# A change to a kernel

A Trainium2 kernel in raw Bass for eight cores. Each change is traced through the code before it is run; then its result is given, and at the end why.

## The inputs

From the reference program:

~~~python
kernel_name = 'mk_seq_postln_d2_jaxref_r8_5086c0'
~~~

The reference program's inputs, by name, type and shape, before any split over the cores:

~~~text
L0_attn_x: float32 [16, 256, 128]
L0_attn_log_A: float32 [128, 32]
L0_attn_B_w: float32 [32, 128]
L0_attn_B_b: float32 [32]
L0_attn_C_w: float32 [32, 128]
L0_attn_C_b: float32 [32]
L0_attn_D_skip: float32 [128]
L0_attn_dt_w: float32 [128, 128]
L0_attn_dt_b: float32 [128]
L0_ffn_w_freq_real: float32 [128, 128]
L0_ffn_w_freq_imag: float32 [128, 128]
L0_ffn_bias: float32 [128]
L1_attn_xk: float32 [4, 128, 128]
L1_attn_xv: float32 [4, 128, 128]
L1_attn_time_decay: float32 [128, 1]
L1_attn_time_first: float32 [128, 1]
L1_attn_time_mix_k: float32 [1, 1, 128]
L1_attn_time_mix_v: float32 [1, 1, 128]
L1_attn_time_mix_r: float32 [1, 1, 128]
L1_attn_Wk: float32 [128, 128]
L1_attn_Wv: float32 [128, 128]
L1_attn_Wr: float32 [128, 128]
L1_attn_Wo: float32 [128, 128]
L1_ffn_w_gate: float32 [352, 128]
L1_ffn_w_up: float32 [352, 128]
L1_ffn_w_down: float32 [128, 352]
~~~

## The kernel

This version passes the check below. Parts that the changes do not touch are left out, as marked.

~~~python
from contextlib import ExitStack
import numpy as np
import concourse.bass as bass
from concourse import mybir
F32 = mybir.dt.float32
BF16 = mybir.dt.bfloat16
ALU = mybir.AluOpType
ACT = mybir.ActivationFunctionType
AX = mybir.AxisListType
CORES = 8
P = 128
BATCH, SEQ = 16, 256
NSEQ = BATCH // CORES
T = NSEQ * SEQ
NT = T // P
TPS = SEQ // P
NST = 32
DL = P // NST
NG = P // DL
QD = P // 32
FF = 352
FCH = [(0, 128), (128, 128), (256, 96)]
NFT = len(FCH)
QB = 16
WGU = 2 * NFT * P
WQN = WGU + FF
LN_EPS = 1e-5
LN_SCALE = P ** -0.5
LN_SHIFT = (LN_EPS / P) ** 0.5
K_CLAMP, K_EPS = 60.0, 1e-8
X_STEPS = 7
SQ_SCALE = (2.0 ** 22 / 6.0) ** 0.5
SQ_BASE = 171.0 * 2.0 ** 15
TIE_DOWN = 1.0 + 2.0 ** -22
VEC_QUOTIENTS = (3,)
W_HALF, W_QUARTER = WQN // 2, WQN // 4
W_GRIDS = {7: 0, 8: 1, 13: 2, 15: 3}
W_SUMS = {14: 0, 16: 1, 17: 2, 18: 3}
W_DIFFS = {19: 0, 24: 1, 26: 2, 28: 3}
(V_DTB, V_BB, V_CB, V_D, V_DECAY, V_FIRST, V_MK, V_MV, V_MR, V_BIAS, V_LOGA) = range(11)
NV = V_LOGA + NG
F_DT = NV
F_ID4 = F_DT + P
F_S0 = F_ID4 + 32
F_BC = F_S0 + QD * DL
F_X = F_BC + 2 * NST
F_RED = F_X + T
F_ID = F_RED + 60
F_END = F_ID + P
F_SECOND = F_X + SEQ
(W_FR, W_FI, W_COS, W_SIN, W_NSIN, W_K, W_V, W_R, W_O, W_CEN, W_G) = range(11)
NW = W_CEN + 1
(C_LAM0, C_FIRST, C_LAM, C_EPS, C_D1, C_1MK, C_1MV, C_1MR) = range(8)
NGL = NG // QD
NF, NM = 2, 6
NB, NH = 4, 8
ITEMS = [((g, g + 1), s) for s in range(NSEQ) for g in range(0, NG, 2)]
NI = len(ITEMS)
N0 = NI // NSEQ
BATCHES = [[i, i + 1] for i in range(0, NI - 2, 2)] + [[NI - 2], [NI - 1]]
BATCH_OF = [b for b, items in enumerate(BATCHES) for _ in items]
B0 = BATCH_OF[N0 - 1] + 1
RED_LAG = 5
VEC_READS = (NI - 1,)
READ_COUNT = [sum(j not in VEC_READS for j in range(i + 1)) for i in range(NI)]
READ_COUNT_V = [sum(j in VEC_READS for j in range(i + 1)) for i in range(NI)]
DT_BANK, U_BANK = (0, 1), (2, 3, 4)
Y_BANK = (5, 6)
NU_BANK = len(U_BANK)
Z_BANK, B_BC, C_BC = 1, 7, 4
DT_HALF, U_HALF = Y_BANK
PREP_BANK = 7
UNITS = [(0, 0, TPS)] + [(1, t, 1) for t in range(TPS)]
NU = len(UNITS)
TILES_TO = [s * TPS + t0 + n for s, t0, n in UNITS]
UNIT_OF = [u for u, (_, _, n) in enumerate(UNITS) for _ in range(n)]
A_BANK, B_BANK = (7, 0, 2), (4, 1, 3)
V_BANK = (Y_BANK[0], Y_BANK[1], Y_BANK[0])
WG_BANK, WU_BANK, WD_BANK = B_BANK[1], B_BANK[2], A_BANK[0]
G_BANK, UP_BANK = (7, 4, 0, 2), (5, 6, 1, 3)
LAST_CHUNK_BANK = UP_BANK[0]
def build(nc, first_in, mats, wq_in, out):
    with ExitStack() as ctx:
        def sb(name, shape, dt=F32):
            return ctx.enter_context(nc.sbuf_tensor(name, shape, dt))
        def sem(name):
            return ctx.enter_context(nc.semaphore(name))
        def sems(name, n=NU):
            return [sem(f"{name}{i}") for i in range(n)]
        first = sb("first", [P, F_END])
# ... lines 91 to 94 left out
        mat = sb("mat", [P, NW + 1, P])
        wq = sb("wq", [P, WQN])
        idle = sb("idle", [P, T], BF16)
        cst = sb("cst", [P, 8])
# ... lines 99 to 115 left out
        wdT = sb("wdT", [P, len(FCH), P])
        wn = sb("wn", [P, WQN])
        wgrid = sb("wgrid", [P, WQN], BF16)
        base = sb("base", [P, 1])
        wam = sb("wam", [P, WQN // QB])
# ... lines 121 to 134 left out
        def both(name, shape, dt=F32):
            return [sb(f"{name}{s}", shape, dt) for s in range(NSEQ)]
# ... lines 137 to 164 left out
        def tiles(name, shape, dt=F32):
            return [sb(f"{name}{t}", shape, dt) for t in range(NT)]
        hg = tiles("hg", [P, FF])
        hv = tiles("hv", [P, FF])
# ... lines 169 to 172 left out
        hri = tiles("hri", [P, FF // QB])
        hqT = tiles("hqT", [P, len(FCH) * P])
        ss4 = tiles("ss4", [P, 1])
        rs4 = tiles("rs4", [P, 1])
        yo = tiles("yo", [P, P])
        bank = [ctx.enter_context(nc.psum_tensor(f"bank{i}", [P, T], F32)) for i in range(8)]
# ... lines 179 to 181 left out
        p_prep = sem("tensor_prep")
        sel_v = sem("selectors_vector"); selp_g = sem("selectors_by_part"); bc_g = sem("bc_weights_repeated"); sel_g = sem("selectors_gpsimd"); w_steps = sem("weight_quant_vector"); w_pool = sem("weight_quant_gpsimd")
        w_grid = sem("weight_grid"); base_ok = sem("grid_base")
        z_mm = sem("dt_product"); b_mm = sem("b_product"); c_mm = sem("c_product")
# ... lines 186 to 194 left out
        y_sb = sem("y_out"); l1_mm = sem("centred_product")
        sq1 = sem("norm1_squares"); rs1 = sem("norm1_rstd"); zc_ok = sem("fourier_rows")
        sq2 = sem("norm2_squares"); rs2 = sem("norm2_rstd"); x2_ok = sem("x2_rows")
        x2_tr = sem("x2_transposed"); x2T_ok = sem("x2_transposed_out")
        k_mm = sem("key_product"); v_mm = sem("value_product"); r_mm = sem("gate_product")
        k_min = sem("key_clamped"); kc_ok = sem("key_exp"); kce_ok = sem("key_first")
        kv_ok = sem("key_value"); kve_ok = sem("key_value_first"); sk_ok = sem("key_scan")
        skv_ok = sem("key_value_scan"); wk_ok = sem("denominator"); wkv_ok = sem("numerator"); wkv0_ok = sem("numerator_vector"); o10_ok = sem("gated_numerator_vector")
        rec_ok = sem("denominator_inverse"); rec_half = sem("denominator_inverse_half"); th_ok = sem("gate_tanh"); o1_ok = sem("gated_numerator")
        oT_ok = sem("time_mix"); z3_mm = sem("time_mix_rows")
        sq3 = sem("norm3_squares"); rs3 = sem("norm3_rstd"); x3_ok = sem("x3_rows")
        xq_v = sems("x_quant_vector", NSEQ); xg_ok = sems("x_grid", NSEQ); hgrid_ok = sems("h_grid", NT); xq_tr = sem("x_quant_transposed"); xqT_ok = sem("x_quant_out")
        gu_mm = sems("gate_up", NT); hg_ok = sems("silu", NT); h_v = sems("h_quant_vector", NT)
        h_q = sems("h_quotient", NT); h_s = sems("h_scaled_back", NT); h_tr = sems("h_transposed", NT); hqT_ok = sems("h_transposed_out", NT)
        z4_mm = sems("ffn_rows", NT); sq4 = sems("norm4_squares", NT); rs4_ok = sems("norm4_rstd", NT)
        yo_ok = sems("out_rows", NT)
        def blocks(a):
            return a.rearrange("p (b e) -> p b e", e=QB)
        def spread(s):
            return s.unsqueeze(2).to_broadcast([P, s.shape[1], QB])
        def seqs(a):
            return a.rearrange("p (s t) -> p s t", s=NSEQ)
        def tile(a, i):
            return a[:, i * P:(i + 1) * P]
        def cols(u):
            _, t0, n = UNITS[u]
            return slice(t0 * P, (t0 + n) * P)
        def tiles_of(u):
            _, t0, n = UNITS[u]
            return range(t0, t0 + n)
        def seq_cols(s):
            return slice(s * SEQ, (s + 1) * SEQ)
        def slots(a, i):
            return a[:, seq_cols(ITEMS[i][1])].unsqueeze(1).to_broadcast([P, 2, SEQ])
        def x_quotient(s):
            return bank[B_BANK[s]][:, 0:SEQ]
        def h_on_grid(t):
            return bank[UP_BANK[t]][:, 0:FF]
        def h_quotient(t):
            return h_on_grid(t) if t in VEC_QUOTIENTS else hn[t][:, :]
        block = ctx.enter_context(nc.Block())
        prepared = {}
        @block.sync
        def _(sp):
# ... lines 239 to 242 left out
            for s in range(NSEQ):
                for j, (dt_done, u_done, n) in enumerate(((hi_dt, hi_u, 1), (hi_dt, hi_u, 2), (lo_dt, lo_u, 2))):
                    sp.wait_ge(dt_done, 2 * s + n)
                    sp.wait_ge(u_done, 2 * s + n)
                    for q in range(QD):
                        sp.dma_start(du3[32 * j:32 * j + 32, :, q, seq_cols(s)],
                                     part[32 * q:32 * q + 32, :, j, seq_cols(s)]).then_inc(moved, 16)
            for t in range(NT):
                sp.wait_ge(yo_ok[t], 1)
                sp.dma_start(out[t * P:(t + 1) * P, :], yo[t][:, :]).then_inc(s_out, 16)
            sp.wait_ge(s_out, 16 * NT)
        @block.gpsimd
        def _(pool):
# ... lines 256 to 275 left out
            def lowest(s):
                c = seq_cols(s)
                for k, (hi, lo) in enumerate(((hi_dt, lo_dt), (hi_u, lo_u))):
                    pool.wait_ge(hi, 2 * s + 2)
                    pool.wait_ge(lo, 2 * s + 1)
                    nc.gpsimd.tensor_tensor(part[:, k, 2, c], rest[:, k, c], part[:, k, 1, c], ALU.subtract).then_inc(lo, 1)
            lowest(0)
            pool.wait_ge(c_ok, 1)
            def second_rest():
                c = seq_cols(1)
                for k, (whole, hi, lo) in enumerate(((dtt, hi_dt, lo_dt), (uu, hi_u, lo_u))):
                    pool.wait_ge(hi, 3)
                    nc.gpsimd.tensor_tensor(rest[:, k, c], whole[:, c], part[:, k, 0, c], ALU.subtract).then_inc(lo, 1)
            def second_dt_u():
                c = seq_cols(1)
                pool.wait_ge(sp_pos, 2)
                pool.wait_ge(sp_abs, 6)
                nc.gpsimd.tensor_tensor(dtt[:, c], pos[:, c], neg[:, c], ALU.add).then_inc(dt_ok, 1)
                pool.wait_ge(dt_ok, 2)
                pool.wait_ge(s_second, 16)
                nc.gpsimd.tensor_tensor(uu[:, c], dtt[:, c], xt[:, c], ALU.mult).then_inc(u_ok, 1)
            def read(i):
                if i == N0:
                    pool.wait_ge(c_ok, 2)
                pool.wait_ge(state_ok, i + 1)
                if i >= NH:
                    pool.wait_ge(red_ok, BATCH_OF[i - NH] + 1)
                nc.gpsimd.tensor_tensor(seqs(pp[i % NH][:, :]), seqs(hh[i % NH][:, :]), slots(crep, i),
                                        ALU.mult).then_inc(read_g, 1)
            def rsqrt(i, u, squares, done):
                s, t0, n = UNITS[u]
                w = slice(t0, t0 + n)
                pool.wait_ge(squares, TILES_TO[u])
                nc.gpsimd.tensor_tensor(rstd[s][:, i, w], ss[s][:, i, w], nhalf[:, w], ALU.pow).then_inc(done, 1)
            def numerator(u):
                s, c = UNITS[u][0], cols(u)
                pool.wait_ge(kve_ok, u + 1)
                pool.wait_ge(skv_ok, u + 1)
                nc.gpsimd.tensor_tensor(wkv[s][:, c], kve[s][:, c], skv[s][:, c], ALU.add).then_inc(wkv_ok, 1)
            def gated(u):
                s, c = UNITS[u][0], cols(u)
                pool.wait_ge(wkv_ok, u)
                pool.wait_ge(th_ok, 2 * u + 2)
                nc.gpsimd.tensor_tensor(o1[s][:, c], th[s][:, c], wkv[s][:, c], ALU.mult).then_inc(o1_ok, 1)
            def normalise_h(t):
                pool.wait_ge(h_v[t], 4)
                nc.gpsimd.tensor_tensor(blocks(hn[t][:, :]), blocks(hv[t][:, :]), spread(hri[t][:, :]),
                                        ALU.mult).then_inc(h_q[t], 1)
            def requantise_h(t):
                pool.wait_ge(h_v[t], 6)
                nc.gpsimd.tensor_tensor(blocks(hv[t][:, :]), blocks(hn[t][:, :]), spread(hsc[t][:, :]),
                                        ALU.mult).then_inc(h_s[t], 1)
            def weights_on_grid(q):
                c = slice(q * W_QUARTER, (q + 1) * W_QUARTER)
                pool.wait_ge(w_grid, 3 + q // 2)
                nc.gpsimd.tensor_tensor(wn[:, c], wn[:, c], wgrid[:, c], ALU.add).then_inc(w_pool, 1)
            def weights_rounded(q):
                c = slice(q * W_QUARTER, (q + 1) * W_QUARTER)
                pool.wait_ge(w_pool, 2 + q)
                nc.gpsimd.tensor_tensor(wn[:, c], wgrid[:, c], wn[:, c], ALU.subtract).then_inc(w_pool, 1)
            def back_on_scales(begin, end):
                c, b = slice(begin, end), slice(begin // QB, end // QB)
                pool.wait_ge(w_pool, 9)
                nc.gpsimd.tensor_tensor(blocks(wq[:, c]), blocks(wn[:, c]), spread(wsc[:, b]), ALU.mult).then_inc(w_pool, 1)
            def rsqrt4(t):
                pool.wait_ge(sq4[t], 1)
                nc.gpsimd.tensor_tensor(rs4[t][:, :], ss4[t][:, :], nhalf[:, 0:1], ALU.pow).then_inc(rs4_ok[t], 1)
            for i in range(NI):
                if i not in VEC_READS:
                    read(i)
                if i == 2:
                    pool.wait_ge(w_steps, 3)
                    nc.gpsimd.tensor_tensor(blocks(wn[:, :]), blocks(wq[:, :]), spread(wri[:, :]), ALU.mult).then_inc(w_pool, 1)
                if i == 4:
                    second_dt_u()
                if i == 6:
                    second_rest()
                if i == 8:
                    lowest(1)
                if i in W_SUMS:
                    weights_on_grid(W_SUMS[i])
                if i in W_DIFFS:
                    weights_rounded(W_DIFFS[i])
                if i == N0 + 4:
                    rsqrt(0, 0, sq1, rs1)
                if i == N0 + 6:
                    rsqrt(1, 0, sq2, rs2)
            back_on_scales(0, WGU)
            back_on_scales(WGU, WQN)
            rsqrt(0, 1, sq1, rs1)
            rsqrt(0, 2, sq1, rs1)
            rsqrt(1, 1, sq2, rs2)
            rsqrt(1, 2, sq2, rs2)
            numerator(1)
            rsqrt(2, 0, sq3, rs3)
            gated(1)
            numerator(2)
            gated(2)
            rsqrt(2, 1, sq3, rs3)
            rsqrt(2, 2, sq3, rs3)
            normalise_h(0)
# ... lines 377 to 380 left out
            requantise_h(2)
            for t in range(NT):
                rsqrt4(t)
        @block.scalar
        def _(act):
            def step(ins, name):
                prepared[name] = len(prepared) + 1
                ins.then_inc(a_prep, 1)
# ... lines 389 to 391 left out
            def softplus(s):
                c = seq_cols(s)
                z = bank[PREP_BANK if s else Z_BANK][:, 0:SEQ]
                act.wait_ge(z_mm, s + 1)
                nc.scalar.activation(neg[:, c], z, ACT.Abs, bias=vec[:, V_DTB:V_DTB + 1]).then_inc(sp_abs, 1)
                act.wait_ge(sp_abs, 3 * s + 1)
                nc.scalar.activation(neg[:, c], neg[:, c], ACT.Exp, scale=-1.0).then_inc(sp_abs, 1)
                act.wait_ge(sp_abs, 3 * s + 2)
                nc.scalar.activation(neg[:, c], neg[:, c], ACT.Ln, bias=1.0).then_inc(sp_abs, 1)
            softplus(0)
            act.wait_ge(a_prep, prepared['minus A'])
            step(nc.scalar.activation(asc[:, :], asc[:, :], ACT.Copy, scale=-1.0), 'A')
            def decay(i):
                act.wait_ge(dt_sp, i + 1)
                if i >= NB:
                    act.wait_ge(state_ok, i - NB + 1)
                a, dt = seqs(av[i % NB][:, :]), seqs(bank[DT_BANK[i % 2]][:, :])
                for k, g in enumerate(ITEMS[i][0]):
                    ins = nc.scalar.activation(a[:, k, 1:SEQ], dt[:, k, 1:SEQ], ACT.Exp, scale=asc[:, g:g + 1])
                ins.then_inc(decay_ok, 1)
            def decay_first():
                g0, g1 = ITEMS[0][0]
                act.wait_ge(half_dt, 1)
                nc.scalar.activation(av[0][:, 1:SEQ], bank[DT_BANK[0]][:, 1:SEQ], ACT.Exp,
                                     scale=asc[:, g0:g0 + 1]).then_inc(half_decay, 1)
                act.wait_ge(dt_sp, 1)
                nc.scalar.activation(av[0][:, SEQ + 1:T], bank[DT_HALF][:, 1:SEQ], ACT.Exp,
                                     scale=asc[:, g1:g1 + 1]).then_inc(decay_ok, 1)
            def split_high(s):
                c = seq_cols(s)
                act.wait_ge(dt_ok, s + 1)
                nc.scalar.activation(part[:, 0, 0, c], dtt[:, c], ACT.Copy).then_inc(hi_dt, 1)
                act.wait_ge(u_ok, s + 1)
                nc.scalar.activation(part[:, 1, 0, c], uu[:, c], ACT.Copy).then_inc(hi_u, 1)
            def split_middle(s):
                c = seq_cols(s)
                act.wait_ge(lo_dt, 2 * s + 1)
                nc.scalar.activation(part[:, 0, 1, c], rest[:, 0, c], ACT.Copy).then_inc(hi_dt, 1)
                act.wait_ge(lo_u, 2 * s + 1)
                nc.scalar.activation(part[:, 1, 1, c], rest[:, 1, c], ACT.Copy).then_inc(hi_u, 1)
            def first_c():
                act.wait_ge(c_mm, 1)
                nc.scalar.activation(crep[:, seq_cols(0)], bank[C_BC][:, 0:SEQ], ACT.Identity,
                                     bias=vec[:, V_CB:V_CB + 1]).then_inc(c_ok, 1)
            def second_b_c():
                c = seq_cols(1)
                act.wait_ge(c_mm, 2)
                nc.scalar.activation(brep[:, c], bank[PREP_BANK][:, 0:SEQ], ACT.Identity,
                                     bias=vec[:, V_BB:V_BB + 1]).then_inc(b_ok, 1)
                nc.scalar.activation(crep[:, c], bank[PREP_BANK][:, SEQ:T], ACT.Identity,
                                     bias=vec[:, V_CB:V_CB + 1]).then_inc(c_ok, 1)
# ... lines 443 to 486 left out
            def weights_grid(step_no):
                h = step_no % 2
                c = slice(h * W_HALF, (h + 1) * W_HALF)
                if step_no < 2:
                    act.wait_ge(w_pool, 1)
                    nc.scalar.activation(wgrid[:, c], wn[:, c], ACT.Square, scale=SQ_SCALE).then_inc(w_grid, 1)
                else:
                    act.wait_ge(w_grid, 1 + h)
                    act.wait_ge(base_ok, 1)
                    nc.scalar.activation(wgrid[:, c], wgrid[:, c], ACT.Identity, bias=base[:, :]).then_inc(w_grid, 1)
            def gate_weights():
                act.wait_ge(p_prep, 5)
                step(nc.scalar.activation(wgT[:, :], bank[WG_BANK][:, 0:FF], ACT.Copy, scale=TIE_DOWN ** -2), 'wgT')
            def up_weights():
                act.wait_ge(p_prep, 6)
                step(nc.scalar.activation(wuT[:, :], bank[WU_BANK][:, 0:FF], ACT.Copy, scale=TIE_DOWN ** -2), 'wuT')
            def down_weights():
                act.wait_ge(p_prep, 7)
                for j, (_, n) in enumerate(FCH):
                    step(nc.scalar.activation(wdT[0:n, j, :], bank[WD_BANK][0:n, j * P:(j + 1) * P], ACT.Copy,
                                              scale=TIE_DOWN ** -2), f'wdT {j}')
            def y_out(u):
                s, c = UNITS[u][0], cols(u)
                act.wait_ge(red_ok, (B0, len(BATCHES))[s])
                nc.scalar.activation(yT[s][:, c], bank[Y_BANK[s]][:, c], ACT.Copy).then_inc(y_sb, 1)
            def squares(i, u, src, done):
                s = UNITS[u][0]
                for k, t in enumerate(tiles_of(u)):
                    nc.scalar.activation(squared[:, i, s, t, :], src(k, t), ACT.Square, scale=LN_SCALE, bias=shift[:, :],
                                         accum_out=ss[s][:, i, t:t + 1]).then_inc(done, 1)
            def squares1(u):
                act.wait_ge(l1_mm, u + 1)
                squares(0, u, lambda k, t: bank[A_BANK[u]][:, 2 * k * P:(2 * k + 1) * P], sq1)
            def squares2(u):
                act.wait_ge(zc_ok, TILES_TO[u])
                squares(1, u, lambda k, t: zc[UNITS[u][0]][:, t, :], sq2)
            def x2_rows(u):
                s = UNITS[u][0]
                act.wait_ge(rs2, u + 1)
                for t in tiles_of(u):
                    nc.scalar.activation(x2[s][:, t, :], zc[s][:, t, :], ACT.Copy, scale=rstd[s][:, 1, t:t + 1]).then_inc(x2_ok, 1)
            def x2_out(u):
                s, c = UNITS[u][0], cols(u)
                act.wait_ge(x2_tr, u + 1)
                nc.scalar.activation(x2T[s][:, c.start + 1:c.stop + 1], bank[A_BANK[u]][:, 0:c.stop - c.start],
                                     ACT.Copy).then_inc(x2T_ok, 1)
            def key(u):
                s, c = UNITS[u][0], cols(u)
                act.wait_ge(k_min, u + 1)
                nc.scalar.activation(kc[s][:, c], kc[s][:, c], ACT.Exp).then_inc(kc_ok, 1)
            def key_first(u):
                s, c = UNITS[u][0], cols(u)
                act.wait_ge(kc_ok, u + 1)
                nc.scalar.activation(kce[s][:, c], kc[s][:, c], ACT.Identity, bias=cst[:, C_EPS:C_EPS + 1],
                                     scale=cst[:, C_FIRST:C_FIRST + 1]).then_inc(kce_ok, 1)
            def gate(u):
                s, c = UNITS[u][0], cols(u)
                act.wait_ge(r_mm, u + 1)
                nc.scalar.activation(th[s][:, c], bank[B_BANK[u]][:, 0:c.stop - c.start], ACT.Tanh, scale=0.5).then_inc(th_ok, 1)
                act.wait_ge(th_ok, 2 * u + 1)
                nc.scalar.activation(th[s][:, c], th[s][:, c], ACT.Identity, bias=1.0).then_inc(th_ok, 1)
            def key_value_first(u):
                s, c = UNITS[u][0], cols(u)
                act.wait_ge(kv_ok, u + 1)
                nc.scalar.activation(kve[s][:, c], kv[s][:, c], ACT.Copy, scale=cst[:, C_FIRST:C_FIRST + 1]).then_inc(kve_ok, 1)
            def squares3(u):
                act.wait_ge(z3_mm, u + 1)
                squares(2, u, lambda k, t: tile(bank[A_BANK[u]][:, :], k), sq3)
            def x3_rows(u):
                s = UNITS[u][0]
                act.wait_ge(rs3, u + 1)
                for k, t in enumerate(tiles_of(u)):
                    nc.scalar.activation(tile(x3[s][:, :], t), tile(bank[A_BANK[u]][:, :], k), ACT.Copy,
                                         scale=rstd[s][:, 2, t:t + 1]).then_inc(x3_ok, 1)
            def x_grid(s):
                act.wait_ge(xq_v[s], 4)
                nc.scalar.activation(xg[s][:, :], x_quotient(s), ACT.Square, scale=SQ_SCALE).then_inc(xg_ok[s], 1)
            def h_grid(t):
                act.wait_ge(h_q[t], 1)
                nc.scalar.activation(hgrid[t][:, :], h_quotient(t), ACT.Square, scale=SQ_SCALE).then_inc(hgrid_ok[t], 1)
            def xq_out(s):
                act.wait_ge(xq_tr, s + 1)
                nc.scalar.activation(xqT[s][:, :], bank[B_BANK[s]][:, SEQ:T], ACT.Copy).then_inc(xqT_ok, 1)
            def silu(t):
                act.wait_ge(gu_mm[t], 1)
                nc.scalar.activation(hg[t][:, :], bank[G_BANK[t]][:, 0:FF], ACT.Silu).then_inc(hg_ok[t], 1)
            def h_out(t):
                act.wait_ge(h_tr[t], 1)
                nc.scalar.activation(hqT[t][:, 0:2 * P], bank[UP_BANK[t]][:, 0:2 * P], ACT.Copy).then_inc(hqT_ok[t], 1)
                if t < NT - 1:
                    nc.scalar.activation(hqT[t][0:96, 2 * P:3 * P], bank[UP_BANK[t]][0:96, 2 * P:3 * P], ACT.Copy).then_inc(hqT_ok[t], 1)
            def squares4(t):
                s, i = divmod(t, TPS)
                act.wait_ge(z4_mm[t], 1)
                nc.scalar.activation(squared[:, 3, s, i, :], bank[G_BANK[t]][:, 0:P], ACT.Square, scale=LN_SCALE, bias=shift[:, :],
                                     accum_out=ss4[t][:, :]).then_inc(sq4[t], 1)
            def out_rows(t):
                act.wait_ge(rs4_ok[t], 1)
                nc.scalar.activation(yo[t][:, :], bank[G_BANK[t]][:, 0:P], ACT.Copy, scale=rs4[t][:, :]).then_inc(yo_ok[t], 1)
            act.wait_ge(shift_ok, 1)
            split_high(0)
            act.wait_ge(a_prep, prepared['A'])
            for i in range(NI):
# ... lines 590 to 601 left out
                prep(i)
                if i in W_GRIDS:
                    weights_grid(W_GRIDS[i])
                if i == N0 + 4:
                    y_out(0)
                if i == N0 + 5:
                    squares1(0)
                if i == N0 + 9:
                    squares2(0)
                if i == N0 + 10:
                    x2_rows(0)
            x2_out(0)
            gate(0)
            key(0)
            y_out(1)
            y_out(2)
            key_first(0)
            squares1(1)
            squares1(2)
            key_value_first(0)
            gate_weights()
            up_weights()
            squares2(1)
            squares2(2)
            down_weights()
            x2_rows(1)
            x2_out(1)
            x2_rows(2)
            key(1)
            x2_out(2)
            key_first(1)
            key_value_first(1)
            squares3(0)
            gate(1)
            key(2)
            key_first(2)
            key_value_first(2)
            gate(2)
            x3_rows(0)
            squares3(1)
            x3_rows(1)
# ... lines 643 to 670 left out
        def _(dve):
# ... lines 672 to 676 left out
            def positive(s):
                c = seq_cols(s)
                dve.wait_ge(sp_abs, 3 * s + 1)
                nc.vector.tensor_scalar(pos[:, c], bank[PREP_BANK if s else Z_BANK][:, 0:SEQ], vec[:, V_DTB:V_DTB + 1], 0.0,
                                        ALU.add, ALU.max).then_inc(sp_pos, 1)
            def first_b():
                c = seq_cols(0)
                dve.wait_ge(b_mm, 1)
                nc.vector.tensor_scalar(brep[:, c], bank[B_BC][:, 0:SEQ], vec[:, V_BB:V_BB + 1], None,
                                        ALU.add).then_inc(b_ok, 1)
            def first_rest(k, whole, hi, lo):
                c = seq_cols(0)
                dve.wait_ge(hi, 1)
                nc.vector.tensor_tensor(rest[:, k, c], whole[:, c], part[:, k, 0, c], ALU.subtract).then_inc(lo, 1)
            def first_dt_u():
                c = seq_cols(0)
                dve.wait_ge(sp_pos, 1)
                dve.wait_ge(sp_abs, 3)
                nc.vector.tensor_tensor(dtt[:, c], pos[:, c], neg[:, c], ALU.add).then_inc(dt_ok, 1)
                dve.wait_ge(dt_ok, 1)
                nc.vector.tensor_tensor(uu[:, c], dtt[:, c], xt[:, c], ALU.mult).then_inc(u_ok, 1)
            def weight_scales():
                dve.wait_ge(s_wq, 16)
                nc.vector.tensor_reduce(wam[:, :], blocks(wq[:, :]), AX.X, ALU.max,
                                        apply_absolute_value=True).then_inc(w_steps, 1)
                dve.wait_ge(w_steps, 1)
                nc.vector.tensor_scalar(wsc[:, :], wam[:, :], TIE_DOWN / 6.0, TIE_DOWN * 1e-12, ALU.mult, ALU.max).then_inc(w_steps, 1)
                dve.wait_ge(w_steps, 2)
                nc.vector.reciprocal(wri[:, :], wsc[:, :]).then_inc(w_steps, 1)
# ... lines 706 to 709 left out
            def item_first():
                c = seq_cols(0)
                dve.wait_ge(b_ok, 1)
                dve.wait_ge(half_u, 1)
                half = bank[U_BANK[0]][:, 0:SEQ]
                nc.vector.tensor_tensor(half, half, brep[:, c], ALU.mult).then_inc(half_drive, 1)
                dve.wait_ge(half_drive, 1)
                dve.wait_ge(half_decay, 1)
                nc.vector.tensor_tensor_scan(hh[0][:, 0:SEQ], av[0][:, 0:SEQ], half, 0.0, ALU.mult, ALU.add).then_inc(half_state, 1)
                first_rest(1, uu, hi_u, lo_u)
                dve.wait_ge(u_sp, 1)
                half = bank[U_HALF][:, 0:SEQ]
                nc.vector.tensor_tensor(half, half, brep[:, c], ALU.mult).then_inc(drive_ok, 1)
                dve.wait_ge(drive_ok, 1)
                dve.wait_ge(decay_ok, 1)
                nc.vector.tensor_tensor_scan(hh[0][:, SEQ:T], av[0][:, SEQ:T], half, 0.0, ALU.mult, ALU.add).then_inc(state_ok, 1)
            def drive(i):
                if i == N0:
                    dve.wait_ge(b_ok, 2)
                dve.wait_ge(u_sp, i + 1)
                driven = seqs(bank[U_BANK[i % NU_BANK]][:, :])
                nc.vector.tensor_tensor(driven, driven, slots(brep, i), ALU.mult).then_inc(drive_ok, 1)
            def scan(i):
                dve.wait_ge(drive_ok, i + 1)
                dve.wait_ge(decay_ok, i + 1)
                if i >= NH:
                    dve.wait_ge(read_g, READ_COUNT[i - NH])
                nc.vector.tensor_tensor_scan(hh[i % NH][:, :], av[i % NB][:, :], bank[U_BANK[i % NU_BANK]][:, :], 0.0,
                                             ALU.mult, ALU.add).then_inc(state_ok, 1)
            def read(i):
                dve.wait_ge(state_ok, i + 1)
                dve.wait_ge(c_ok, 1 if i < N0 else 2)
                if i >= NH:
                    dve.wait_ge(red_ok, BATCH_OF[i - NH] + 1)
                nc.vector.tensor_tensor(seqs(pp[i % NH][:, :]), seqs(hh[i % NH][:, :]), slots(crep, i),
                                        ALU.mult).then_inc(read_v, 1)
            def fourier_rows(u):
                s = UNITS[u][0]
                dve.wait_ge(rs1, u + 1)
                for k, t in enumerate(tiles_of(u)):
                    nc.vector.scalar_tensor_tensor(zc[s][:, t, :], bank[A_BANK[u]][:, (2 * k + 1) * P:(2 * k + 2) * P],
                                                   rstd[s][:, 0, t:t + 1], cb_rep[:, :], ALU.mult, ALU.add).then_inc(zc_ok, 1)
            def clamp(u):
                s, c = UNITS[u][0], cols(u)
                dve.wait_ge(k_mm, u + 1)
                nc.vector.tensor_scalar(kc[s][:, c], bank[A_BANK[u]][:, 0:c.stop - c.start], K_CLAMP, None,
                                        ALU.min).then_inc(k_min, 1)
            def decayed_sum(u, total, values, done):
                s, c = UNITS[u][0], cols(u)
                start = 0.0
                if c.start:
                    dve.wait_ge(done, u)
                    start = total[s][:, c.start:c.start + 1]
                nc.vector.tensor_tensor_scan(total[s][:, c.start + 1:c.stop + 1], lam_row[:, c], values[s][:, c], start,
                                             ALU.mult, ALU.add).then_inc(done, 1)
            def key_scan(u):
                dve.wait_ge(kc_ok, u + 1)
                decayed_sum(u, sk, kc, sk_ok)
            def key_value(u):
                s, c = UNITS[u][0], cols(u)
                dve.wait_ge(kc_ok, u + 1)
                dve.wait_ge(v_mm, u + 1)
                nc.vector.tensor_tensor(kv[s][:, c], kc[s][:, c], bank[V_BANK[u]][:, 0:c.stop - c.start],
                                        ALU.mult).then_inc(kv_ok, 1)
            def key_value_scan(u):
                dve.wait_ge(kv_ok, u + 1)
                decayed_sum(u, skv, kv, skv_ok)
            def denominator(u):
                s, c = UNITS[u][0], cols(u)
                dve.wait_ge(kce_ok, u + 1)
                dve.wait_ge(sk_ok, u + 1)
                nc.vector.tensor_tensor(wk[s][:, c], kce[s][:, c], sk[s][:, c], ALU.add).then_inc(wk_ok, 1)
            def first_half_inverse():
                dve.wait_ge(wk_ok, 1)
                nc.vector.reciprocal(rec[0][:, 0:P], wk[0][:, 0:P]).then_inc(rec_half, 1)
            def inverse(u):
                s, c = UNITS[u][0], cols(u) if u else slice(P, SEQ)
                dve.wait_ge(wk_ok, u + 1)
                nc.vector.reciprocal(rec[s][:, c], wk[s][:, c]).then_inc(rec_ok, 1)
            def first_numerator():
                dve.wait_ge(kve_ok, 1)
                dve.wait_ge(skv_ok, 1)
                nc.vector.tensor_tensor(wkv[0][:, :], kve[0][:, :], skv[0][:, 0:SEQ], ALU.add).then_inc(wkv0_ok, 1)
            def first_gated():
                dve.wait_ge(wkv0_ok, 1)
                dve.wait_ge(th_ok, 2)
                nc.vector.tensor_tensor(o1[0][:, :], th[0][:, :], wkv[0][:, :], ALU.mult).then_inc(o10_ok, 1)
            def time_mix(u):
                s, c = UNITS[u][0], cols(u)
                dve.wait_ge(rec_ok, u + 1)
                if u == 0:
                    dve.wait_ge(rec_half, 1)
                    dve.wait_ge(o10_ok, 1)
                else:
                    dve.wait_ge(o1_ok, u)
                nc.vector.tensor_tensor(oT[s][:, c], o1[s][:, c], rec[s][:, c], ALU.mult).then_inc(oT_ok, 1)
            def quantise_x(s, begin, end):
                c, b = slice(0, SEQ), slice(0, SEQ // QB)
                for step in range(begin, end):
                    if step == 0:
                        dve.wait_ge(x3_ok, (s + 1) * TPS)
                    else:
                        dve.wait_ge(xq_v[s], step)
                    if step == 0:
# ... lines 814 to 829 left out
            def hidden(t, begin, end):
                for step in range(begin, end):
                    if step == 0:
                        dve.wait_ge(hg_ok[t], 1)
                        ins = nc.vector.tensor_tensor(hv[t][:, :], hg[t][:, :], bank[UP_BANK[t]][:, 0:FF], ALU.mult)
                    else:
                        dve.wait_ge(h_v[t], step)
                    if step == 1:
# ... lines 838 to 844 left out
            def quotient_h(t):
                dve.wait_ge(h_v[t], 4)
                nc.vector.tensor_tensor(blocks(h_quotient(t)), blocks(hv[t][:, :]), spread(hri[t][:, :]),
                                        ALU.mult).then_inc(h_q[t], 1)
            def round_h(t):
                dve.wait_ge(hgrid_ok[t], 1)
                nc.vector.scalar_tensor_tensor(h_on_grid(t), hgrid[t][:, :], SQ_BASE, h_quotient(t), ALU.add,
                                               ALU.add).then_inc(h_v[t], 1)
                dve.wait_ge(h_v[t], 5)
                nc.vector.scalar_tensor_tensor(hn[t][:, :], hgrid[t][:, :], SQ_BASE, h_on_grid(t), ALU.add,
                                               ALU.subtract).then_inc(h_v[t], 1)
            def rescale_h(t):
                dve.wait_ge(h_v[t], 6)
                nc.vector.tensor_tensor(blocks(hv[t][:, :]), blocks(hn[t][:, :]), spread(hsc[t][:, :]),
                                        ALU.mult).then_inc(h_s[t], 1)
            def last_h_out(t):
                dve.wait_ge(h_tr[t], 1)
                nc.vector.tensor_copy(hqT[t][0:96, 2 * P:3 * P], bank[LAST_CHUNK_BANK][0:96, 2 * P:3 * P]).then_inc(hqT_ok[t], 1)
            dve.wait_ge(g_prep, 2 + 3 * NSEQ + NB)
            item_first()
            weight_scales()
            drive(1)
            for i in range(1, NI):
                if i + 1 < NI:
                    drive(i + 1)
                scan(i)
                if i - 1 in VEC_READS:
                    read(i - 1)
                if i == 4:
                    positive(1)
                if i == NI - 1:
                    if i in VEC_READS:
                        read(i)
                    clamp(0)
                if i == N0 + 6:
                    fourier_rows(0)
            key_scan(0)
            key_value(0)
            key_value_scan(0)
            denominator(0)
            first_half_inverse()
            fourier_rows(1)
            fourier_rows(2)
            inverse(0)
            first_numerator()
            first_gated()
            time_mix(0)
            clamp(1)
            key_scan(1)
            key_value(1)
            denominator(1)
            clamp(2)
            key_value_scan(1)
            inverse(1)
# ... lines 899 to 921 left out
        def _(pe):
            def mm(o, lhsT, rhs, start=True, stop=True, **kw):
                return nc.tensor.matmul(o, lhsT, rhs, start=start, stop=stop, **kw)
# ... lines 925 to 935 left out
            def spread_to(o, i, src, each, stacked):
                groups, s = ITEMS[i]
                c = seq_cols(s)
                for k, g in enumerate(groups):
# ... lines 940 to 943 left out
                    elif i < NM:
                        for j in range(3):
                            ins = mm(to, selp[:, gl - 1, q, :, :].rearrange("p d n -> p (d n)"), each[:, j, c], j == 0, j == 2)
                    else:
                        ins = mm(to, sel[:, gl, :, :].rearrange("p d n -> p (d n)"), stacked[:, q, c])
                return ins
            def spread_first():
                c = seq_cols(0)
                lhs = [sel32[:, g, :, :].rearrange("p d n -> p (d n)") for g in ITEMS[0][0]]
                pe.wait_ge(sel_v, 1)
                pe.wait_ge(dt_ok, 1)
                mm(bank[DT_BANK[0]][:, 0:SEQ], lhs[0], dtt[:, c]).then_inc(half_dt, 1)
                pe.wait_ge(u_ok, 1)
                mm(bank[U_BANK[0]][:, 0:SEQ], lhs[0], uu[:, c]).then_inc(half_u, 1)
                mm(bank[DT_HALF][:, 0:SEQ], lhs[1], dtt[:, c]).then_inc(dt_sp, 1)
                mm(bank[U_HALF][:, 0:SEQ], lhs[1], uu[:, c]).then_inc(u_sp, 1)
# ... lines 960 to 980 left out
            def skip(s):
                pe.wait_ge(a_prep, prepared['diag'])
                pe.wait_ge(s_second, 16)
                mm(bank[Y_BANK[s]][:, 0:SEQ], diag[:, :], xt[:, s * SEQ:(s + 1) * SEQ], True, False,
                   skip_group_check=True)
# ... lines 986 to 999 left out
            def second_dt():
                pe.wait_ge(s_second, 16)
                pe.wait_ge(b_ok, 1)
                mm(bank[PREP_BANK][:, 0:SEQ], w_dt, xt[:, seq_cols(1)]).then_inc(z_mm, 1)
            def second_b_c():
                pe.wait_ge(sp_abs, 4)
                pe.wait_ge(sp_pos, 2)
                mm(bank[PREP_BANK][:, 0:SEQ], w_b, xt[:, seq_cols(1)]).then_inc(b_mm, 1)
                mm(bank[PREP_BANK][:, SEQ:T], w_c, xt[:, seq_cols(1)]).then_inc(c_mm, 1)
            def weights(o, parts, by=ident):
                for at, n, src, m in parts:
                    ins = mm(o[0:n, at:at + m], src, by[0:m, 0:m])
                ins.then_inc(p_prep, 1)
# ... lines 1013 to 1027 left out
                    mm(o[:, 0:P], mat[:, W_COS, :], pq[:, 0, :], True, False)
                    mm(o[:, 0:P], mat[:, W_NSIN, :], pq[:, 1, :], False, False)
                    mm(o[:, 0:P], ident, ident, False, True).then_inc(p_prep, 1)
                if g == 15:
                    pe.wait_ge(a_prep, prepared['mfftT'])
                    mm(o[:, 0:P], mfftT[:, :], mat[:, W_CEN, :]).then_inc(p_prep, 1)
                if g == 17:
                    pe.wait_ge(a_prep, prepared['mfftC'])
                    mm(o[:, 0:P], mat[:, W_CEN, :], mfftC[:, :])
                    mm(o[:, P:2 * P], biasb[:, :], mat[:, W_CEN, :])
                    mm(o[:, 2 * P:3 * P], mat[:, W_O, :], mat[:, W_CEN, :]).then_inc(p_prep, 1)
            def gate_up_transposes():
                pe.wait_ge(w_pool, 10)
                weights(bank[WG_BANK], [(f, P, wq[0:n, j * P:(j + 1) * P], n) for j, (f, n) in enumerate(FCH)])
                weights(bank[WU_BANK], [(f, P, wq[0:n, (NFT + j) * P:(NFT + j + 1) * P], n) for j, (f, n) in enumerate(FCH)])
            def down_transposes():
                pe.wait_ge(w_pool, 11)
                pe.wait_ge(k_min, 1)
                weights(bank[WD_BANK], [(j * P, n, wq[:, WGU + f:WGU + f + n], P) for j, (f, n) in enumerate(FCH)],
                        mat[:, W_CEN, :])
            def centred(u):
                s = UNITS[u][0]
                pe.wait_ge(y_sb, u + 1)
                if u == 0:
                    pe.wait_ge(a_prep, prepared['woc'])
                for k, t in enumerate(tiles_of(u)):
                    ins = mm(bank[A_BANK[u]][:, 2 * k * P:(2 * k + 2) * P], tile(yT[s][:, :], t),
                             mat[:, W_CEN:W_G + 1, :].rearrange("p a d -> p (a d)"))
                ins.then_inc(l1_mm, 1)
            def x2_transpose(u):
                s = UNITS[u][0]
                pe.wait_ge(x2_ok, TILES_TO[u])
                for k, t in enumerate(tiles_of(u)):
                    ins = nc.tensor.transpose(tile(bank[A_BANK[u]][:, :], k), x2[s][:, t, :], ident)
                ins.then_inc(x2_tr, 1)
            def product(i, o, u, done):
                s, c = UNITS[u][0], cols(u)
                mm(o, wmix[:, 2 * i, :], x2T[s][:, c.start + 1:c.stop + 1], True, False)
                mm(o, wmix[:, 2 * i + 1, :], x2T[s][:, c], False, True).then_inc(done, 1)
            def value_product(u):
                c = cols(u)
                pe.wait_ge(x2T_ok, u + 1)
                if u == 1:
                    pe.wait_ge(y_sb, NU)
                if u == 2:
                    pe.wait_ge(kv_ok, 1)
                product(1, bank[V_BANK[u]][:, 0:c.stop - c.start], u, v_mm)
            def key_product(u):
                c = cols(u)
                pe.wait_ge(x2T_ok, u + 1)
                product(0, bank[A_BANK[u]][:, 0:c.stop - c.start], u, k_mm)
            def gate_product(u):
                c = cols(u)
                if u == 0:
                    pe.wait_ge(state_ok, NI - 2)
                else:
                    pe.wait_ge(a_prep, prepared['wgT' if u == 1 else 'wuT'])
                product(2, bank[B_BANK[u]][:, 0:c.stop - c.start], u, r_mm)
            def keep_warm(n, b):
                for _ in range(n):
                    mm(bank[b][:, :], idle[:, 0:P], idle[:, :])
            def time_mix_rows(u):
                s = UNITS[u][0]
                pe.wait_ge(kv_ok, u + 1)
                if u == 0:
                    pe.wait_ge(a_prep, len(prepared))
                for k, t in enumerate(tiles_of(u)):
                    o = tile(bank[A_BANK[u]][:, :], k)
                    mm(o, x2T[s][:, 1 + t * P:1 + (t + 1) * P], mat[:, W_CEN, :], True, False)
                    if k == 0:
                        pe.wait_ge(oT_ok, u + 1)
                    ins = mm(o, tile(oT[s][:, :], t), woc[:, :], False, True)
                ins.then_inc(z3_mm, 1)
            def xq_transpose(s):
                pe.wait_ge(xq_v[s], X_STEPS)
                for k, t in enumerate(range(TPS)):
                    ins = nc.tensor.transpose(bank[B_BANK[s]][:, SEQ + k * P:SEQ + (k + 1) * P], tile(xq[s][:, :], t), ident)
                ins.then_inc(xq_tr, 1)
            def gate_up(t):
                s, i = divmod(t, TPS)
                pe.wait_ge(xqT_ok, s + 1)
                mm(bank[G_BANK[t]][:, 0:FF], tile(xqT[s][:, :], i), wgT[:, :])
                mm(bank[UP_BANK[t]][:, 0:FF], tile(xqT[s][:, :], i), wuT[:, :]).then_inc(gu_mm[t], 1)
            def h_transpose(t):
                pe.wait_ge(h_s[t], 1)
                for j, (f, n) in enumerate(FCH):
                    b = LAST_CHUNK_BANK if t == NT - 1 and j == NFT - 1 else UP_BANK[t]
                    ins = nc.tensor.transpose(bank[b][0:n, j * P:(j + 1) * P], hv[t][:, f:f + n], ident)
                ins.then_inc(h_tr[t], 1)
            def down_residual(t):
                s, i = divmod(t, TPS)
                pe.wait_ge(hg_ok[t], 1)
                mm(bank[G_BANK[t]][:, 0:P], ident, tile(x3[s][:, :], i), True, False)
            def down(t):
                o = bank[G_BANK[t]][:, 0:P]
                pe.wait_ge(hqT_ok[t], 2)
                for j, (f, n) in enumerate(FCH):
                    ins = mm(o, hqT[t][0:n, j * P:(j + 1) * P], wdT[0:n, j, :], False, j == len(FCH) - 1)
                ins.then_inc(z4_mm[t], 1)
            summed = 0
            for i in range(NI):
                if i:
                    spread_item(i)
                else:
                    spread_first()
                if i == 5:
                    skip(0)
                if i == N0 + 2:
                    skip(1)
                prep(i)
                while summed < len(BATCHES) and BATCHES[summed][-1] + RED_LAG <= i:
                    reduce_batch(summed)
                    summed += 1
# ... lines 1141 to 1186 left out
            down(1)
            keep_warm(4, UP_BANK[0])
            h_transpose(2)
            down_residual(2)
# ... lines 1191 to 1194 left out
def constants():
    i = np.arange(P)
    ang = 2.0 * np.pi * ((i[:, None] * i[None, :]) % P) / P
    cos, sin = np.cos(ang), np.sin(ang)
    centre = np.eye(P) - 1.0 / P
    red = np.zeros((DL, NST, 60), np.float32)
    for dl in range(DL):
        red[dl, :, 28 + dl] = 1.0
    id4 = np.tile(np.eye(32, dtype=np.float32), (QD, 1))
    id4[3 * 32:] = 0.0
    f = lambda a: a.astype(np.float32)
    return f(np.eye(P)), f(centre), f(cos), f(sin), f(-sin), id4, red.reshape(P, 60)
def layout(v):
# ... lines 1208 to 1210 left out
    rep = lambda n: np.tile(a(n).reshape(-1, 1), (DL, 1))
# ... lines 1212 to 1227 left out
def kernel(**inputs):
# ... lines 1229 to 1235 left out
    ins = {n: nc.dram_tensor(n, v.shape, mybir.dt.from_np(v.dtype), kind="ExternalInput").ap() for n, v in maps[0].items()}
    out = nc.dram_tensor("out_rows", (T, P), F32, kind="ExternalOutput").ap()
# ... lines 1238 to 1241 left out
~~~

## The check

Each version is built for the chip and then run in the instruction-level simulator with its race detector on. The run must end, and the outputs must be finite and agree with the reference within bounds. A version can fail by a data race, a semaphore race, a deadlock, NaN or inf, wrong values, a read of memory that it has not written, or a refusal by the build. The simulator fills memory that was never written with NaN and refuses most reads of bytes that still belong to an earlier tile. The race detector takes semaphore waits and drains, with what follows from them, as order. Queue order serves between TensorE's matmuls and transposes, except in the row-tile case below; on another engine it does not order a compute instruction's write after an earlier compute instruction's read, whatever the distance. It also counts as data races, when nothing orders them, two engines on one PSUM bank and 32-partition quadrant, reads included; two matmuls from different row tiles of one tiling mode into one bank and quadrant; and two Pool instructions in which different Q7 cores both read or both write the same 16 partitions, the cores being counted from each operand's start partition. A wait on an engine's compute instruction covers its earlier compute instructions. Most reads of SBUF or PSUM bytes last written under another tensor's name are refused, padding included.

## Change 1, to the kernel above

~~~diff
--- before.py
+++ after.py
@@ -34,9 +34,11 @@
 TIE_DOWN = 1.0 + 2.0 ** -22
 VEC_QUOTIENTS = (3,)
 W_HALF, W_QUARTER = WQN // 2, WQN // 4
-W_GRIDS = {7: 0, 8: 1, 13: 2, 15: 3}
-W_SUMS = {14: 0, 16: 1, 17: 2, 18: 3}
-W_DIFFS = {19: 0, 24: 1, 26: 2, 28: 3}
+W_GRIDS = {4: 0, 7: 1, 8: 2, 13: 3}
+W_SUMS = {12: 0, 14: 1, 16: 2, 18: 3}
+W_DIFFS = {19: 0, 23: 1, 25: 2, 27: 3}
+W_SCALED = (0, WGU // 2, WGU, WQN)
+W_BACK = 29
 (V_DTB, V_BB, V_CB, V_D, V_DECAY, V_FIRST, V_MK, V_MV, V_MR, V_BIAS, V_LOGA) = range(11)
 NV = V_LOGA + NG
 F_DT = NV
@@ -205,7 +207,7 @@
         sq3 = sem("norm3_squares"); rs3 = sem("norm3_rstd"); x3_ok = sem("x3_rows")
         xq_v = sems("x_quant_vector", NSEQ); xg_ok = sems("x_grid", NSEQ); hgrid_ok = sems("h_grid", NT); xq_tr = sem("x_quant_transposed"); xqT_ok = sem("x_quant_out")
         gu_mm = sems("gate_up", NT); hg_ok = sems("silu", NT); h_v = sems("h_quant_vector", NT)
-        h_q = sems("h_quotient", NT); h_s = sems("h_scaled_back", NT); h_tr = sems("h_transposed", NT); hqT_ok = sems("h_transposed_out", NT)
+        h_q = sems("h_quotient", NT); h_s = sems("h_scaled_back", NT); h_tr = sems("h_transposed", NT); hqT_ok = sems("h_transposed_out", NT); hqT_rest = sems("h_third_chunk_out", NT)
         z4_mm = sems("ffn_rows", NT); sq4 = sems("norm4_squares", NT); rs4_ok = sems("norm4_rstd", NT)
         yo_ok = sems("out_rows", NT)
         def blocks(a):
@@ -343,7 +345,7 @@
             for i in range(NI):
                 if i not in VEC_READS:
                     read(i)
-                if i == 2:
+                if i == 0:
                     pool.wait_ge(w_steps, 3)
                     nc.gpsimd.tensor_tensor(blocks(wn[:, :]), blocks(wq[:, :]), spread(wri[:, :]), ALU.mult).then_inc(w_pool, 1)
                 if i == 4:
@@ -352,6 +354,8 @@
                     second_rest()
                 if i == 8:
                     lowest(1)
+                if i == W_BACK:
+                    back_on_scales(*W_SCALED[0:2])
                 if i in W_SUMS:
                     weights_on_grid(W_SUMS[i])
                 if i in W_DIFFS:
@@ -360,8 +364,8 @@
                     rsqrt(0, 0, sq1, rs1)
                 if i == N0 + 6:
                     rsqrt(1, 0, sq2, rs2)
-            back_on_scales(0, WGU)
-            back_on_scales(WGU, WQN)
+            back_on_scales(*W_SCALED[1:3])
+            back_on_scales(*W_SCALED[2:4])
             rsqrt(0, 1, sq1, rs1)
             rsqrt(0, 2, sq1, rs1)
             rsqrt(1, 1, sq2, rs2)
@@ -574,7 +578,7 @@
                 act.wait_ge(h_tr[t], 1)
                 nc.scalar.activation(hqT[t][:, 0:2 * P], bank[UP_BANK[t]][:, 0:2 * P], ACT.Copy).then_inc(hqT_ok[t], 1)
                 if t < NT - 1:
-                    nc.scalar.activation(hqT[t][0:96, 2 * P:3 * P], bank[UP_BANK[t]][0:96, 2 * P:3 * P], ACT.Copy).then_inc(hqT_ok[t], 1)
+                    nc.scalar.activation(hqT[t][0:96, 2 * P:3 * P], bank[UP_BANK[t]][0:96, 2 * P:3 * P], ACT.Copy).then_inc(hqT_rest[t], 1)
             def squares4(t):
                 s, i = divmod(t, TPS)
                 act.wait_ge(z4_mm[t], 1)
@@ -620,13 +624,13 @@
             squares1(2)
             key_value_first(0)
             gate_weights()
+            squares2(1)
             up_weights()
-            squares2(1)
             squares2(2)
-            down_weights()
             x2_rows(1)
             x2_out(1)
             x2_rows(2)
+            down_weights()
             key(1)
             x2_out(2)
             key_first(1)
@@ -858,8 +862,8 @@
                 nc.vector.tensor_tensor(blocks(hv[t][:, :]), blocks(hn[t][:, :]), spread(hsc[t][:, :]),
                                         ALU.mult).then_inc(h_s[t], 1)
             def last_h_out(t):
-                dve.wait_ge(h_tr[t], 1)
-                nc.vector.tensor_copy(hqT[t][0:96, 2 * P:3 * P], bank[LAST_CHUNK_BANK][0:96, 2 * P:3 * P]).then_inc(hqT_ok[t], 1)
+                dve.wait_ge(h_tr[t], 2)
+                nc.vector.tensor_copy(hqT[t][0:96, 2 * P:3 * P], bank[LAST_CHUNK_BANK][0:96, 2 * P:3 * P]).then_inc(hqT_rest[t], 1)
             dve.wait_ge(g_prep, 2 + 3 * NSEQ + NB)
             item_first()
             weight_scales()
@@ -882,8 +886,8 @@
             key_value(0)
             key_value_scan(0)
             denominator(0)
+            fourier_rows(1)
             first_half_inverse()
-            fourier_rows(1)
             fourier_rows(2)
             inverse(0)
             first_numerator()
@@ -1037,11 +1041,11 @@
                     mm(o[:, P:2 * P], biasb[:, :], mat[:, W_CEN, :])
                     mm(o[:, 2 * P:3 * P], mat[:, W_O, :], mat[:, W_CEN, :]).then_inc(p_prep, 1)
             def gate_up_transposes():
-                pe.wait_ge(w_pool, 10)
+                pe.wait_ge(w_pool, 11)
                 weights(bank[WG_BANK], [(f, P, wq[0:n, j * P:(j + 1) * P], n) for j, (f, n) in enumerate(FCH)])
                 weights(bank[WU_BANK], [(f, P, wq[0:n, (NFT + j) * P:(NFT + j + 1) * P], n) for j, (f, n) in enumerate(FCH)])
             def down_transposes():
-                pe.wait_ge(w_pool, 11)
+                pe.wait_ge(w_pool, 12)
                 pe.wait_ge(k_min, 1)
                 weights(bank[WD_BANK], [(j * P, n, wq[:, WGU + f:WGU + f + n], P) for j, (f, n) in enumerate(FCH)],
                         mat[:, W_CEN, :])
@@ -1113,15 +1117,18 @@
                 for j, (f, n) in enumerate(FCH):
                     b = LAST_CHUNK_BANK if t == NT - 1 and j == NFT - 1 else UP_BANK[t]
                     ins = nc.tensor.transpose(bank[b][0:n, j * P:(j + 1) * P], hv[t][:, f:f + n], ident)
-                ins.then_inc(h_tr[t], 1)
+                    if b == LAST_CHUNK_BANK or j == (NFT - 2 if t == NT - 1 else NFT - 1):
+                        ins.then_inc(h_tr[t], 1)
             def down_residual(t):
                 s, i = divmod(t, TPS)
                 pe.wait_ge(hg_ok[t], 1)
                 mm(bank[G_BANK[t]][:, 0:P], ident, tile(x3[s][:, :], i), True, False)
             def down(t):
                 o = bank[G_BANK[t]][:, 0:P]
-                pe.wait_ge(hqT_ok[t], 2)
+                pe.wait_ge(hqT_ok[t], 1)
                 for j, (f, n) in enumerate(FCH):
+                    if j == NFT - 1:
+                        pe.wait_ge(hqT_rest[t], 1)
                     ins = mm(o, hqT[t][0:n, j * P:(j + 1) * P], wdT[0:n, j, :], False, j == len(FCH) - 1)
                 ins.then_inc(z4_mm[t], 1)
             summed = 0
~~~

### Trace

1. Hunks in order.
 - W_GRIDS, W_SUMS, W_DIFFS move to other items; W_SCALED = (0, 384, 768, 1120) and W_BACK = 29 are new.
 - Semaphores `hqT_rest`, one per tile, are new.
 - On Pool, the `wn = wq * wri` product moves from item 2 to item 0.
 - On Pool, `back_on_scales` becomes three calls, the first at item 29; this touches `wq`, `wn`, `w_pool`.
 - `h_out`: the third-chunk copy increments `hqT_rest[t]` instead of `hqT_ok[t]`.
 - ScalarE order: `squares2(1)` goes before `up_weights()`, and `down_weights()` after `x2_rows(2)`.
 - `last_h_out` waits for `h_tr[t]` 2 and increments `hqT_rest[t]`.
 - VectorE order: `fourier_rows(1)` goes before `first_half_inverse()`.
 - The TensorE waits on `w_pool` become 11 and 12.
 - `h_transpose`: the increment moves into the loop under a condition.
 - `down`: waits `hqT_ok` 1, then `hqT_rest` 1 before chunk 2.

2. Schedule of the weight steps. NI = 32, N0 = 16, WQN = 1120, half 560, quarter 280. Does each `w_pool` count still name the right instruction? The product gives 1 and sums 0..3 (items 12, 14, 16, 18) give 2..5. Differences 0..3 (items 19, 23, 25, 27) give 6..9. `weights_rounded(q)` waits 2 + q, which is sum q. At item 29 `back_on_scales(0, 384)` waits 9, then gives 10; the two later calls give 11 and 12. The counts match.

3. ScalarE side of the grid. Step 0 at item 4 waits `w_pool` 1; steps 2 and 3 wait `w_grid` 1 + h, so 1 and 2. Sums 0 and 1 wait `w_grid` 3 (step 2, ScalarE item 8); sums 2 and 3 wait 4 (step 3, item 13). The quarters 0..560 and 560..1120 match the halves. For `w_grid`, Pool at item 12 needs only ScalarE item 8, and at item 16 only item 13, so no cycle shows here.

4. Product at item 0. Can Pool stall for ever on `pool.wait_ge(w_steps, 3)`? VectorE runs `item_first()` and then `weight_scales()`, which waits for `s_wq` and its own steps. `item_first` needs ScalarE and TensorE, and its waits are mostly on half-item products; the printed lines have none on the Pool product. `lowest(0)` comes before the loop. The wait ends.

5. In-place `wq`. `back_on_scales(0, 384)` overwrites bytes that the product and `tensor_reduce` read. The wait on `w_pool` 9 covers Pool's earlier product, and the product itself waited for `w_steps` 3, after the reduce. The blocks are 0:24, 24:48 and 48:70, which are whole. `gate_up_transposes` reads `wq` 0..768 and waits 11; `down_transposes` reads 768..1120 and waits 12. Both close.

6. ScalarE reorder. `squares2(1)` waits `zc_ok` 3, from `fourier_rows(1)`, which waits `rs1` 2. That comes from Pool after `squares1(1)`, already earlier on ScalarE. VectorE reaches `fourier_rows(1)` after `denominator(0)`, whose `kce_ok` 1 comes from the earlier `key_first(0)`. No cycle. The relative order of wgT, wuT and wdT in `prepared` is unchanged.

7. Does the later `down_weights` close a cycle? `time_mix_rows(0)` waits for `len(prepared)`, and `x2_out(1)`, now before `down_weights`, waits `x2_tr` 2. That would deadlock only if TensorE issued `time_mix_rows(0)` before `x2_transpose(1)`; the TensorE order there is left out. `gate_product(2)` needs only wuT, which comes earlier. No fault follows from the printed lines.

8. VectorE reorder. `rec[0][:, 0:P]` is read only by `time_mix(0)`, which still waits `rec_half` 1. `fourier_rows(1)` reads bank 0 and writes `zc[1]`, neither touched by the reciprocal. It closes.

9. `h_transpose` by hand. UP_BANK = (5, 6, 1, 3) and LAST_CHUNK_BANK = UP_BANK[0] = 5. The condition is `if b == LAST_CHUNK_BANK or j == (NFT - 2 if t == NT - 1 else NFT - 1)`.
 - t = 3: j = 0 has b = 3, no increment; j = 1 increments to 1; j = 2 has b = 5 and increments to 2. `h_out(3)` takes bank 3 after 1, and `last_h_out(3)` takes bank 5 after 2. Correct.
 - t = 1: b = 6, so one increment at j = 2. t = 2: b = 1, likewise.
 - t = 0: b = UP_BANK[0] = 5 for every j. The first half of the condition is true at j = 0, 1 and 2, so `h_tr[0]` goes 1, 2, 3.

10. Who reads at t = 0? `h_out(0)` has `act.wait_ge(h_tr[t], 1)`, then reads `bank[UP_BANK[t]][:, 0:2 * P]`, bank 5 columns 0..255. The value 1 now means that only the transpose into columns 0..127 is complete. The j = 1 transpose writes columns 128..255 of the same bank, and j = 2 writes columns 256..383 on partitions 0..95. Nothing in `h_out` waits for 2 or 3.

11. Could something else order them? ScalarE and TensorE are separate queues, and a wait on a compute instruction's increment covers that instruction and the engine's earlier compute instructions, not later ones. The second ScalarE copy, of columns 256..383, also has no further wait, so it is unordered after j = 2. Even disjoint columns would not help. The Trainium skill's PSUM page says that two engines on one bank and quadrant at once collide, reads included. The call order around `h_out(0)` is left out; an incidental later wait on TensorE there cannot be assumed.

12. `down` itself. `hqT_ok[t]` receives one increment for each tile, and `hqT_rest[t]` one, from `h_out` for t < 3 or from `last_h_out` for t = 3. Chunks 0 and 1 read `hqT` columns 0..255 after `hqT_ok`, chunk 2 after `hqT_rest`. The counts are right and no wait starves.

13. Weighing. The weight schedule, the split of the third chunk and tile 3 hold. Tile 0 is the fault: because bank 5 is both its own bank and LAST_CHUNK_BANK, its first transpose already releases the ScalarE reads. A detector that works by ordering would report bank 5, TensorE write against ScalarE read, ahead of any wrong value. The deadlock of step 7 rests on unseen order and ranks below. The forecast is a data race.

Verdict before the run: it fails with a data race (chance of passing: 5 in 100).

### Result

The version failed with a data race.

~~~text
PsumBankConflict: PSUM bank conflict (core 0): Activation READ(bank5) and the earlier PE WRITE(bank5) both use PSUM bank 5, partitions 0-31, and nothing orders them: the earlier instruction is PE instruction #348 and engine Activation is only synchronized with PE instructions through #346.
Prior Instruction I-1523 :  PE Matmult out=[dt.float32@bank5_set+256:[[512, 96], [1, 128]]] in=[dt.float32@first_set+854:[[982, 128], [1, 128]], dt.float32@hv0_set+256:[[352, 128], [1, 96]]] start_tensor_calc=True stop_tensor_calc=True is_transpose=True tile_size=(128, 128) tile_position=(0, 0)  update:S[h_transposed0]++1
Current Instruction I-621 : ACT Activation wait:S[h_transposed0]>=1 out=[dt.float32@hqT0_set:[[384, 128], [1, 256]]] in=[dt.float32@bank5_set:[[512, 128], [1, 256]], 0, 1, 0] func=ActivationFunctionType.Copy  update:S[h_transposed_out0]++1
~~~

## Trying a fix

Steps 9 and 10 found this fault. In the message, Activation I-621 is `h_out(0)` reading bank5 after `h_transposed0` >= 1, which covers PE only through #346. PE #348, I-1523, is the j = 2 transpose, which reads hv0 from column 256. The repair must restrict the early increment to tile 3.

~~~diff
--- before.py
+++ after.py
@@ -1118,5 +1118,5 @@
                     b = LAST_CHUNK_BANK if t == NT - 1 and j == NFT - 1 else UP_BANK[t]
                     ins = nc.tensor.transpose(bank[b][0:n, j * P:(j + 1) * P], hv[t][:, f:f + n], ident)
-                    if b == LAST_CHUNK_BANK or j == (NFT - 2 if t == NT - 1 else NFT - 1):
+                    if j == NFT - 1 or (t == NT - 1 and j == NFT - 2):
                         ins.then_inc(h_tr[t], 1)
             def down_residual(t):
~~~

For tiles 0 to 2 the only increment now follows j = 2, so a wait for 1 covers all three transposes. Tile 3 still counts 1 after j = 1 in bank 3 and 2 after j = 2 in bank 5, which `h_out(3)` and `last_h_out(3)` expect. No waited count changes. The remaining risk is a second fault that the first one hid, such as the moved `down_weights` or the earlier bank 3 read. Chance of passing: 90 in 100.

The patched version passed the check.

The run confirms the patched version in the simulator; it was not run on a chip. The patch cures the fault: tiles 0 to 2 release the reader after j = 2, and tile 3 keeps its two increments. It gives up no part of the change. The try's "must restrict the early increment to tile 3" is too strong, since a wait for 3 in `h_out(0)` would also order its reads. No other printed place shows the same slip.

## Why change 1 failed

The deciding rule comes from the check's description: a wait on an engine's compute instruction covers that instruction and its earlier compute instructions, never later ones. Before the change the single increment came after the loop, on the last transpose, so a wait for 1 covered all three.

A chip could be harmed: the Trainium skill's PSUM page says that two engines on one bank and quadrant at the same time collide, and the copy could also take columns not yet transposed (not run).

The trace in hindsight. The trace's forecast of a data race was right. Step 9 decided it by counting the increments for each tile, and steps 10 and 11 followed them to the reader in `h_out(0)`.

Step 11 noted that the call order around `h_out(0)` is left out; the message settles that doubt. Step 7's possible deadlock rested on left-out TensorE order. The patched version keeps the moved ScalarE calls and passes, so that doubt is closed for the simulator.

To carry over. When an increment moves into a loop under a condition, evaluate the condition for every tile, count the increments, and see which writes each waited count covers. A bank constant that aliases another tile's own bank can make the first of several writes release the reader.
